# A change to a kernel

A Trainium2 kernel in raw Bass. Each change is traced through the code before it is run; then its result is given, and at the end why.

## The inputs

From the reference program:

~~~python
kernel_name = 'mk_vit_tower_postln_d1_tok_img768_r4_0e045a'
~~~

The reference program's inputs, by name, type and shape:

~~~text
x: float32 [64, 3, 224, 224]
L0_tok_W: float32 [192, 768]
L0_attn_log_slope: float32 [12]
L0_attn_Wq: float32 [192, 192]
L0_attn_Wk: float32 [192, 192]
L0_attn_Wv: float32 [192, 192]
L0_attn_Wo: float32 [192, 192]
L0_attn_Wg1: float32 [192, 16]
L0_attn_Wg2: float32 [16, 192]
L0_attn_ln_w: float32 [192]
L0_attn_ln_b: float32 [192]
L0_ffn_slots: float32 [64, 192]
L0_ffn_scale: float32 [64]
L0_ffn_fc1_weight: float32 [64, 192, 768]
L0_ffn_fc1_bias: float32 [64, 768]
L0_ffn_fc2_weight: float32 [64, 768, 192]
L0_ffn_fc2_bias: float32 [64, 192]
L0_ffn_norm_weight: float32 [192]
~~~

## The kernel

This version passes the check below. Parts that the changes do not touch are left out, as marked.

~~~python
from contextlib import ExitStack
import concourse.bass as bass
from concourse import mybir
F32 = mybir.dt.float32
F32R = mybir.dt.float32r
ALU = mybir.AluOpType
ACT = mybir.ActivationFunctionType
AX = mybir.AxisListType.X
NB, C_IN, IMG, PATCH = 64, 3, 224, 16
GRID = IMG // PATCH
TOK = GRID * GRID
T = TOK // 2
PT = 2 * TOK
NP = NB // 2
D = 192
KP = PATCH * PATCH * C_IN // 128
G = D // 2
H = 12
HD = D // H
HA = 8
HB = H - HA
DA, DB = HA * HD, HB * HD
# ... lines 23 to 28 left out
S = 64
# ... lines 30 to 50 left out
LG_AT = 2 * D
def vit_tower(nc, xT, W, Wq, Wk, Wv, Wo, Wg1, Wg2, log_slope, row_slope, ln_w, ln_b, slots, scale, fc1, fc1b, fc2, fc2b,
# ... lines 53 to 58 left out
    with ExitStack() as ctx:
        def sb(name, shape):
            return ctx.enter_context(nc.sbuf_tensor(name, shape, F32))
        def sb_r(name, shape):
            return ctx.enter_context(nc.sbuf_tensor(name, shape, F32R))
        def sem(name):
            return ctx.enter_context(nc.semaphore(name))
        ps = ctx.enter_context(nc.psum_tensor("ps", [128, 8, BANK], F32))
# ... lines 67 to 69 left out
        ident = sb("ident", [128, 128])
# ... lines 71 to 74 left out
        def placer(at):
            at = [at]
            def place(name, shape, dtype=F32):
                size = 4
# ... lines 79 to 93 left out
        kA, kB = place("kA", [128, PT]), place("kB", [128, TOK])
# ... lines 95 to 131 left out
        hb = sb("hb", [T, 4, D])
        t2 = sb("t2", [T, 4, D])
        gn = sb("gn", [T, 4, D])
        h2 = sb("h2", [T, 4, D])
        xn = sb("xn", [T, 4, D])
        tokT = sb("tokT", [G, 2, PT])
        slT = sb("slT", [G, 2, S])
# ... lines 139 to 143 left out
        lnw, lnb, nw = sb("lnw", [T, D]), sb("lnb", [T, D]), sb("nw", [T, D])
        slst = sb("slst", [S, 4])
        st1, mv1 = sb("st1", [T, 4, 6]), sb("mv1", [T, 4, 2])
        st2, mv2 = sb("st2", [T, 4, 6]), sb("mv2", [T, 4, 2])
# ... lines 148 to 159 stand in the diff
        cst = sb("cst", [128, TOK])
        st3, mv3 = sb("st3", [T, DEEP, 4, 6]), sb("mv3", [T, DEEP, 4, 2])
        rstd3, nb3 = sb("rstd3", [T, DEEP, 4]), sb("nb3", [T, DEEP, 4])
# ... lines 163 to 175 left out
        kt_mm, kts_rdy, s_mm, s_sb = sem("kt_mm"), sem("kts_rdy"), sem("s_mm"), sem("s_sb")
        w_split, tables = sem("w_split"), sem("tables")
        zh_rdy, zl_rdy = sem("zh_rdy"), sem("zl_rdy")
        g_mm, g_sb = sem("g_mm"), sem("g_sb")
        q_mm, q_sb = sem("q_mm"), sem("q_sb")
# ... lines 181 to 183 left out
        val_mm, pv_mm, og_sb = sem("val_mm"), sem("pv_mm"), sem("og_sb")
# ... lines 185 to 187 left out
        t1_rdy, t2_rdy = sem("t1_rdy"), sem("t2_rdy")
        mv2_rdy, ra_rdy = sem("mv2_rdy"), sem("ra_rdy")
        ve1_rdy, ve2_rdy, ve4_rdy, nrb_rdy = sem("ve1_rdy"), sem("ve2_rdy"), sem("ve4_rdy"), sem("nrb_rdy")
# ... lines 191 to 199 stand in the diff
        dt_mm, DT_sb = sem("dt_mm"), sem("DT_sb")
        y_mm, y_sb, yT_mm, yT_sb = sem("y_mm"), sem("y_sb"), sem("yT_mm"), sem("yT_sb")
        cb_mm, cb_sb, comb_stored = sem("cb_mm"), sem("cb_sb"), sem("comb_stored")
# ... lines 203 to 229 left out
        def phase3(eng, step):
            for n in range(DEEP):
                step(n, n, 0)
# ... lines 233 to 238 stand in the diff
        @block.sync
        def _(sp):
# ... lines 241 to 253 left out
            for at in (D, D + ZL):
                sp.dma_start(wqst[:, :, at:at + RANK], Wg1).then_inc(qk_loaded, 16)
# ... lines 256 to 264 left out
            def store_comb(j):
                sp.wait_ge(cb_sb, j + 1)
                sp.dma_start(comb_dram[j], cst[:, :]).then_inc(comb_stored, 16)
# ... lines 268 to 323 left out
            def load_y2(u0, u1, p0, p1, there):
                for a in range(2):
                    rows = slice(64 * a + 2 * u0, 64 * a + 2 * u1)
# ... lines 327 to 346 left out
        def _(pool):
# ... lines 348 to 359 left out
            pool.affine_select(out=mask[:, :], in_=mask[:, :], compare_op=ALU.is_ge, fill=0.0, base=0,
                               pattern=[[-HD, HA]], channel_multiplier=1).then_inc(mask_st, 1)
            pool.wait_ge(mask_st, 2)
            pool.affine_select(out=mask[:, :], in_=mask[:, :], compare_op=ALU.is_ge, fill=0.0, base=HD - 1,
                               pattern=[[HD, HA]], channel_multiplier=-1).then_inc(mask_st, 1)
# ... lines 365 to 380 left out
            def slot_norms():
                pool.wait_ge(sl_st, 1)
                pool.tensor_tensor(slst[:, 1:2], slst[:, 0:1], expo[0:S, 1, 0:1], ALU.pow).then_inc(sl_st, 1)
                pool.wait_ge(sl_st, 2)
                pool.tensor_scalar(slst[:, 1:2], slst[:, 1:2], EPS, None, ALU.max).then_inc(sl_st, 1)
            def step(i, c, d, e, f, more):
                low_h(i, 0)
                if at_start(i):
                    causal_decays()
# ... lines 390 to 401 stand in the diff
                qa = qA[:, :, :].rearrange("p b (a c m) -> p b a c m", a=2, c=2)[:, :, :, 1]
                pool.tensor_tensor(qd[:, 0:2], qa[:, 0], qa[:, 1], ALU.add).then_inc(qs_rdy, 1)
                pool.wait_ge(q_sb, 2 * i + 2)
                pool.tensor_tensor(qd[:, 2], qB[:, 0, T:TOK], qB[:, 1, T:TOK], ALU.add).then_inc(qs_rdy, 1)
                pool.wait_ge(qs_rdy, 2 * i + 1)
                pool.tensor_tensor(qd[:, 0:2], qd[:, 0:2], qdec[:, 0].unsqueeze(1).to_broadcast([128, 2, T]),
                                   ALU.mult).then_inc(qd_rdy, 1)
                pool.wait_ge(qs_rdy, 2 * i + 2)
                pool.tensor_tensor(qd[:, 2], qd[:, 2], qdec[:, 1], ALU.mult).then_inc(qd_rdy, 1)
# ... lines 411 to 421 left out
            def inverse_norms(j):
                pool.wait_ge(nrm_rdy, j + 1)
                pool.tensor_tensor(invn[:, :], nrm[:, :], expo[0:T, 0], ALU.pow).then_inc(invn_rdy, 1)
# ... lines 425 to 430 left out
            def token_scales(j):
                pool.wait_ge(mv2_rdy, 4 * j + 4)
                pool.tensor_tensor(ve2[:, 0], mv2[:, :, 1], expo[0:T, 3], ALU.add).then_inc(ve2_rdy, 1)
                pool.tensor_scalar(ve2[:, 1], mv2[:, :, 1], 1.0 + EPS, EPS * EPS, ALU.mult, ALU.add)\
                    .then_inc(ve2_rdy, 1)
                pool.wait_ge(ve2_rdy, 2 * j + 2)
                if not (isinstance(j, int) and j == 0):
# ... lines 438 to 450 stand in the diff
                if not (isinstance(j, int) and j == 0):
                    pool.wait_ge(cb_mm, j)
                pool.tensor_tensor(Cn[:, :, :], Ec[:, :, :], crec[:, :].unsqueeze(2).to_broadcast([T, 4, S]),
                                   ALU.mult).then_inc(Cn_rdy, 1)
            phase1(pool, step)
            one, last = NP - 2, NP - 1
# ... lines 457 to 467 stand in the diff
            def slot_step(u, n, v):
                if not (isinstance(u, int) and u < 2):
# ... lines 470 to 481 left out
            def bias(p, n):
# ... lines 483 to 498 left out
        def _(act):
            act.wait_ge(slopes_loaded, 32)
            act.wait_ge(dist_st, 4)
            def decays(heads):
                for h in heads:
                    c = h if h < HA else HA + h
                    act.activation(dec[:, h, :], dist[:, :], ACT.Exp, scale=slope[:, c:c + 1]).then_inc(dec_exp, 1)
            def round_x(i, k):
                act.wait_ge(x_loaded, 16 * i + 16)
                c = slice(k * KP // 2, (k + 1) * KP // 2)
                act.activation(xh[:, c], x_sb[:, c], ACT.Copy).then_inc(xh_rdy, 1)
# ... lines 510 to 513 left out
            act.activation(kdec[:, :], slope[:, :], ACT.Exp, scale=left[:, 0:1]).then_inc(tables, 1)
            for g in range(2):
                act.activation(qdec[:, g], steps[:, :], ACT.Exp, scale=rslope[:, g:g + 1]).then_inc(tables, 1)
            act.wait_ge(parity_rdy, 2)
            act.wait_ge(zeroed, 2)
            def use_table(func):
                act.activation(warm[:, 1:2], warm[:, 0:1], func)
            def step(i, c, d, e, f, more):
                if c:
                    for g, n in enumerate((slice(0, PT), slice(PT, COLS))):
                        act.wait_ge(og_sb, 2 * i - 1 + g)
                        act.activation(ogh[:, n], og[:, n], ACT.Copy).then_inc(ogh_rdy, 1)
                if d:
                    second_norm(i - 2)
# ... lines 528 to 541 stand in the diff
                act.activation(kA[:, :], ps[:, K_AT[0], 0:PT], ACT.Silu).then_inc(k_sb, 1)
                act.wait_ge(q_mm, 2 * i + 1)
                act.activation(qA[:, 0], ps[:, Q_AT[0], 0:PT], ACT.Silu, scale=parity[:, 0:1])
                act.activation(qA[:, 1], ps[:, Q_AT[0], 0:PT], ACT.Silu, scale=parity[:, 1:2]).then_inc(q_sb, 1)
                turned_v(i, 0)
                act.wait_ge(q_mm, 2 * i + 2)
                act.activation(zs[0:GZ, :], ps[DB:DB + GZ, Q_AT[1], 0:PT], ACT.Copy).then_inc(zh_rdy, 1)
# ... lines 549 to 554 left out
                for a in range(2):
                    for b in range(2):
                        last = act.activation(qB[DB * a:DB * a + DB, b],
# ... lines 558 to 567 stand in the diff
                act.activation(gt[:, 0:PT], ps[:, 0, 0:PT], ACT.Tanh, scale=0.5).then_inc(g_sb, 1)
                act.wait_ge(g_mm, 2 * i + 2)
                for a in range(2):
# ... lines 571 to 583 stand in the diff
                src = ps[0:T, V_AT[a], 0:2 * D].rearrange("p (j q d) -> p j q d", q=2, d=HD)
                act.activation(dst[:, :, 0:4:3, :], src, ACT.Silu).then_inc(v_sb, 1)
            def squares(j):
                for t in range(4):
                    act.wait_ge(gn_rdy, 4 * j + t + 1)
                    act.activation(ysq[:, t], gn[0:T, t], ACT.Square, accum_out=ss[:, t:t + 1]).then_inc(ss_rdy, 1)
            def second_norm(j):
# ... lines 591 to 593 left out
                for t in range(4):
                    act.activation(h2[0:T, t], t2[0:T, t], ACT.Identity, scale=ra[:, 0, t:t + 1],
                                   bias=mur[:, t:t + 1]).then_inc(h2_rdy, 1)
            def turned_h(i):
                act.wait_ge(hT_mm, 2 * i + 1)
                act.activation(hT[:, 0], ps[:, 0, 0:PT], ACT.Copy).then_inc(hT_sb, 1)
                act.wait_ge(hT_sb, i + 1)
# ... lines 601 to 655 stand in the diff
                    .then_inc(gelu_rdy, 1)
                if not (isinstance(u, int) and u == 0):
# ... lines 658 to 663 left out
            def out_step(p, n, w):
# ... lines 665 to 668 left out
                for t in range(4):
                    act.activation(o_sb[:, n, t], res[:, n, t], ACT.Identity,
                                   bias=nb3[:, n, t:t + 1], scale=rstd3[:, n, t:t + 1]).then_inc(o_rdy, 1)
# ... lines 672 to 675 left out
        def _(dve):
            dve.memset(ident[:, :], 0.0).then_inc(ident_st, 1)
# ... lines 678 to 685 left out
            dve.tensor_copy(zs[:, :].rearrange("p (a n) -> p a n", a=2), vpad[0:ZK, 0:2, 0:TOK]).then_inc(zeroed, 1)
            dve.wait_ge(mask_st, 3)
            for b in range(2):
                dve.reduce_sum(parity[:, b:b + 1], mask[:, b:HA:2], AX).then_inc(parity_rdy, 1)
            dve.wait_ge(ident_st, 2)
            dve.tensor_tensor(pick[:, :], ident[:, 0:S], ident[:, S:128], ALU.add).then_inc(pick_sum, 1)
# ... lines 692 to 746 left out
            def first_norm(j, x):
# ... lines 748 to 754 left out
                for t in tiles(x):
                    dve.scalar_tensor_tensor(t2[0:T, t], product_of(t), mv1[:, t, 0:1], lnw[:, :],
                                             ALU.subtract, ALU.mult).then_inc(t1_rdy, 1)
            def residual(j, x):
                dve.wait_ge(rstd1_rdy, 2 * j + x + 1)
                for a, t in enumerate(tiles(x)):
                    dve.wait_ge(t1_rdy, 4 * j + 2 * x + a + 1)
                    dve.scalar_tensor_tensor(t2[0:T, t], t2[0:T, t], rstd1[:, t:t + 1], hb[0:T, t],
                                             ALU.mult, ALU.add).then_inc(t2_rdy, 1)
# ... lines 764 to 770 left out
            def tokens(j):
# ... lines 772 to 778 stand in the diff
                                             ALU.subtract, ALU.mult).then_inc(gn_rdy, 1)
            def token_norms(j):
                dve.wait_ge(ss_rdy, 4 * j + 4)
                dve.wait_ge(ra_rdy, j + 1)
                dve.tensor_tensor(nra[:, :], ss[:, :], amp, ALU.mult).then_inc(nra_rdy, 1)
                dve.wait_ge(nra_rdy, j + 1)
                dve.tensor_tensor(nrb[:, :], nra[:, :], amp, ALU.mult).then_inc(nrb_rdy, 1)
                dve.wait_ge(nrb_rdy, j + 1)
                dve.tensor_scalar(nrm[:, :], nrb[:, :], EPS * EPS, None, ALU.max).then_inc(nrm_rdy, 1)
# ... lines 788 to 796 stand in the diff
                    dve.tensor_tensor(hT[64 * x:64 * x + 64, 1], ps[0:64, 1, 0:PT], kA[0:64, :],
# ... lines 798 to 808 left out
            def gated(i, g):
                c = slice(0, PT) if g == 0 else slice(PT, COLS)
                dve.wait_ge(pv_mm, 2 * i + g + 1)
# ... lines 812 to 833 stand in the diff
            def token_sums(j):
                dve.wait_ge(Ec_rdy, j + 1)
                dve.reduce_sum(csum[:, :], Ec[:, :, :], AX).then_inc(csum_rdy, 1)
                dve.wait_ge(csum_rdy, j + 1)
                dve.reciprocal(crec[:, :], csum[:, :]).then_inc(crec_rdy, 1)
            def step(i, c, d, e, f, more):
# ... lines 840 to 846 left out
                if isinstance(i, int) and i == 1:
                    slots_kept()
                if d:
# ... lines 850 to 870 stand in the diff
                if c:
# ... lines 872 to 881 left out
                    dve.wait_ge(tables, 3)
# ... lines 883 to 913 stand in the diff
            mean_shifts(one)
# ... lines 915 to 942 stand in the diff
                dve.wait_ge(tr_mm, u + 1)
                dve.tensor_copy(hgT[:, :, :].rearrange("p (x j) b -> p x (j b)", x=2), ps[:, 2:4, 0:FH])\
                    .then_inc(hgT_rdy, 1)
                if not (isinstance(u, int) and u < Y2):
# ... lines 947 to 967 left out
            def shift(p, n):
                dve.wait_ge(rstd3_rdy, p + 1)
                dve.scalar_tensor_tensor(nb3[:, n], mv3[:, n, :, 0], -1.0, rstd3[:, n],
                                         ALU.mult, ALU.mult).then_inc(nb3_rdy, 1)
# ... lines 972 to 974 left out
        def _(pe):
            pe.wait_ge(ident_st, 2)
            def idle_products(bank, count):
                for _ in range(count):
                    pe.matmul(ps[:, bank, 0:128], ident[:, :], ident[:, :], start=True, stop=True)
            def product(out, hi, lo, x_hi, x_lo, start, stop):
                pe.matmul(out, hi, x_lo, start=start, stop=False)
                pe.matmul(out, lo, x_hi, start=False, stop=False)
# ... lines 983 to 989 stand in the diff
                        if bank == Q_AT[1]:
# ... lines 991 to 996 stand in the diff
                    for w, h in ((hi, hTl), (lo, hTh), (hi, hTh)):
                        for g, (bank, m) in enumerate(zip(banks, groups)):
                            rows = slice(64 * g, 64 * g + 64)
                            last = w is hi and h is hTh
                            mm = pe.matmul(ps[0:m.stop - m.start, bank, 0:PT], w[rows, 1, m], h[rows, 1],
                                           start=False, stop=last)
                            if last:
                                mm.then_inc(done, 1)
# ... lines 1005 to 1011 left out
            def gate(i):
                pe.wait_ge(q_sb, 2 * i + 2)
                pe.wait_ge(zl_rdy, i + 1)
                pe.matmul(ps[:, 0, 0:PT], gw[:, 0:DA], zs[:, :], start=True, stop=True).then_inc(g_mm, 1)
                pe.matmul(ps[0:DB, 1, 0:PT], gw[:, DA:D], zs[:, :], start=True, stop=True).then_inc(g_mm, 1)
# ... lines 1017 to 1022 left out
            def project_out(j, x):
# ... lines 1024 to 1030 left out
                for o, w in ((ogh, wol), (ogl, woh), (ogh, woh)):
                    for a in range(2):
                        rows = slice(DB * a, DB * a + DB)
                        mm = pe.matmul(ps[0:T, SC_AT + 2 * x + a, 0:D], o[rows, n], w[rows, 1],
                                       start=False, stop=(o is ogh and w is woh))
                mm.then_inc(wo_mm, 1)
# ... lines 1037 to 1044 stand in the diff
                            pe.wait_ge(xl0_rdy, k - KP // 2 + 1)
                        else:
                            pe.wait_ge(xl_rdy, KP * i + k + 1)
                        mm = product(ps[:, 0, 0:PT], wh[:, k], wl[:, k], xh[:, k], xl[:, k], k == 0, k == KP - 1)
# ... lines 1049 to 1052 left out
            def scores(i, k, c):
                if k == 0:
                    pe.wait_ge(k_sb, 2 * i + 1)
                    pe.wait_ge(q_sb, 2 * i + 1)
# ... lines 1057 to 1059 left out
                for mt in range(2):
                    n = slice(k * TOK + mt * T, k * TOK + mt * T + T) if k < 2 else slice(mt * T, mt * T + T)
                    for r in range(4):
                        rows = slice(32 * r, 32 * r + 32)
                        keys, queries = (kA, qA) if k < 2 else (kB, qB)
                        mm = pe.matmul(ps[0:T, SC_AT + r, mt * TOK:(mt + 1) * TOK].rearrange("p (b n) -> p b n", b=2),
                                       keys[rows, n], queries[rows, :, n], start=True, stop=True)
                mm.then_inc(sc_mm, 1)
# ... lines 1068 to 1075 stand in the diff
                    for r in range(4):
                        a, pair = (x, r) if x < 2 else (r // 2, HA // 2 + r % 2)
                        v = vpad[:, 2 * a].rearrange("p (j q d) -> p j q d", q=4, d=HD)
                        mm = pe.matmul(ps[32 * r:32 * r + 32, 7, 2 * HD * x:2 * HD * x + 2 * HD]
# ... lines 1080 to 1083 left out
            def values(i, k):
                if k == 0:
                    pe.wait_ge(kts_rdy, i + 1)
# ... lines 1087 to 1089 left out
                for mt in range(2):
                    for odd in range(2):
                        for r in range(4):
                            a, h = (k, 2 * r + odd) if k < 2 else (r // 2, HA + 2 * (r % 2) + odd)
                            at = (a * TOK if k < 2 else 0) + mt * T
# ... lines 1095 to 1102 left out
            def carried(i, g):
                for x in ((0, 1), (2,))[g]:
                    for r in range(4):
                        rows, at = slice(32 * r, 32 * r + 32), (x * TOK if x < 2 else 0) + T
                        mm = pe.matmul(ps[rows, 6 + g, at:at + T], state[rows, x], qd[rows, x],
                                       start=False, stop=(x > 0))
                mm.then_inc(pv_mm, 1)
            def slot_inputs_turned(j, bank, at):
                pe.wait_ge(y_sb, j + 1)
                pe.transpose(ps[:, bank, at:at + 2 * S], ysb[:, 0:128], ident[:, :])
                for odd in range(2):
                    mm = pe.matmul(ps[64 * odd:64 * odd + 64, bank, at + 2 * S:at + 3 * S], ysb[:, 128:D],
                                   ident[:, odd:128:2], start=True, stop=True)
                mm.then_inc(yT_mm, 1)
# ... lines 1117 to 1156 stand in the diff
                    pe.wait_ge(hT_sb, i + 1)
                    for t in range(4):
                        at = (t % 2) * D
                        mm = pe.transpose(ps[0:T, 6 + t // 2, at:at + 128], hT[:, 0, t * T:(t + 1) * T], ident[:, :])
                    mm.then_inc(ht_mm, 1)
                else:
                    pe.wait_ge(hx_rdy, 2 * i + 2)
                    for mt in range(2):
                        for a in range(2):
                            rows, at, n = slice(64 * a, 64 * a + 64), mt * D + 128, (2 * a + mt) * T
                            mm = pe.matmul(ps[0:T, 6 + a, at:at + 64], hT[rows, 1, n:n + T],
                                           ident[rows, rows], start=True, stop=True)
            def step(i, c, d, e, f, more):
                embed(i, 0, c, e)
                if isinstance(i, int) and i == 1:
# ... lines 1172 to 1189 stand in the diff
                    pe.wait_ge(w_split, 12)
                rows_of_v(i, 0)
                rows_of_v(i, 1)
                h_turned(i, 0)
# ... lines 1194 to 1269 stand in the diff
            def fc2_pair(u, n):
                pe.wait_ge(hgT_rdy, u + 1)
                if not (isinstance(u, int) and u < 2):
                    pe.wait_ge(y2st_rdy, u - 1)
                for k in range(FJ):
                    for s in range(2):
                        at = 64 * half_of(s, k // 3)
# ... lines 1277 to 1279 left out
            def slot_step(u, n, v):
# ... lines 1281 to 1290 left out
                for x in range(2):
                    f = slice(x * FH, (x + 1) * FH)
# ... lines 1293 to 1298 stand in the diff
                        at, half = 64 * half_of(s, x), slice(64 * s, 64 * s + 64)
                        mm = pe.matmul(ps[at:at + 64, x, 0:FH], yT1[half, u], w1v[n][half, 2, f],
# ... lines 1301 to 1328 left out
def kernel(**inputs):
# ... lines 1330 to 1334 left out
    def rows(w):
# ... lines 1336 to 1370 left out
~~~

## The check

Each version is built for the chip and then run in the instruction-level simulator with its race detector on. The run must end, and the outputs must be finite and agree with the reference within bounds. A version can fail by a data race, a semaphore race, a deadlock, NaN or inf, wrong values, a read of memory that it has not written, or a refusal by the build. The simulator fills memory that was never written with NaN and refuses most reads of bytes that still belong to an earlier tile.

## Change 1, to the kernel above

~~~diff
--- before.py
+++ after.py
@@ -148,12 +148,13 @@
         rstd1, ve1, ve2, ra = sb("rstd1", [T, 4]), sb("ve1", [T, 4]), sb("ve2", [T, 2, 4]), sb("ra", [T, 2, 4])
         rstd2, amp, mur = ra[:, 0], ra[:, 1], sb("mur", [T, 4])
         ss, nra, nrb, nrm, invn, cosc = (sb(n, [T, 4]) for n in ("ss", "nra", "nrb", "nrm", "invn", "cosc"))
+        size, size_last = sb("size", [T, 4]), sb("size_last", [T, 4])
         expo = sb("expo", [128, 4, 4])
         ve = sb("ve", [128, DEEP, 4])
         Es = sb("Es", [128, TOK])
         lneg, lsum, lrec = (sb(n, [128, 1]) for n in ("lneg", "lsum", "lrec"))
         DT = sb("DT", [T, 2, 128])
-        Lt, Lc, Ec, Cn = (sb(n, [T, 4, S]) for n in ("Lt", "Lc", "Ec", "Cn"))
+        Lc, Ec, Cn = (sb(n, [T, 4, S]) for n in ("Lc", "Ec", "Cn"))
         cmx, csum, crec = (sb(n, [T, 4]) for n in ("cmx", "csum", "crec"))
         ysb, ysq = sb("ysb", [128, D]), sb("ysq", [T, 4, D])
         warm = sb("warm", [1, 2])
@@ -191,9 +192,10 @@
         mur_rdy = sem("mur_rdy")
         h2_rdy, gn_rdy, xn_rdy, ss_rdy = sem("h2_rdy"), sem("gn_rdy"), sem("xn_rdy"), sem("ss_rdy")
         nra_rdy, nrm_rdy, invn_rdy, cosc_rdy = (sem(n) for n in ("nra_rdy", "nrm_rdy", "invn_rdy", "cosc_rdy"))
+        size_rdy = sem("size_rdy")
         h2_stored = sem("h2_stored")
         tokT_mm, tokT_sb = sem("tokT_mm"), sem("tokT_sb")
-        lg_mm, Lt_rdy, lneg_rdy = sem("lg_mm"), sem("Lt_rdy"), sem("lneg_rdy")
+        lg_mm, lg_sb, lneg_rdy = sem("lg_mm"), sem("lg_sb"), sem("lneg_rdy")
         Es_rdy, lrec_rdy = sem("Es_rdy"), sem("lrec_rdy")
         lt_mm, cmx_rdy, Lc_rdy, Ec_rdy = (sem(n) for n in ("lt_mm", "cmx_rdy", "Lc_rdy", "Ec_rdy"))
         csum_rdy, crec_rdy, Cn_rdy = sem("csum_rdy"), sem("crec_rdy"), sem("Cn_rdy")
@@ -233,6 +235,7 @@
             with eng.Fori(1, NP // DEEP) as w:
                 for n in range(DEEP):
                     step(DEEP * w + n, n, w)
+        CB_AT = 3 * S
         def at_start(w):
             return isinstance(w, int) and w == 0
         block = ctx.enter_context(nc.Block())
@@ -390,12 +393,12 @@
                 if c:
                     first_norm(i - 1, 0)
                 if d:
-                    scaled_tokens(i - 2)
+                    inverse_norms(i - 2)
                 low_h(i, 1)
                 if c:
                     first_norm(i - 1, 1)
                 if d:
-                    inverse_norms(i - 2)
+                    unit_tokens(i - 2)
                 if more:
                     split_x(i + 1, range(KP // 2))
                 pool.wait_ge(q_sb, 2 * i + 1)
@@ -438,13 +441,12 @@
                     pool.wait_ge(cosc_rdy, j)
                 pool.tensor_tensor(ra[:, :, :], ve2[:, :, :], expo[0:T, 0].unsqueeze(1).to_broadcast([T, 2, 4]),
                                    ALU.pow).then_inc(ra_rdy, 1)
-            def scaled_tokens(j):
-                pool.wait_ge(ra_rdy, j + 1)
-                pool.wait_ge(gn_rdy, 4 * j + 4)
+            def unit_tokens(j):
+                pool.wait_ge(cosc_rdy, j + 1)
                 if not (isinstance(j, int) and j == 0):
                     pool.wait_ge(y_mm, j)
                 for t in range(4):
-                    pool.tensor_tensor(xn[0:T, t], gn[0:T, t], amp[:, t:t + 1].to_broadcast([T, D]), ALU.mult)\
+                    pool.tensor_tensor(xn[0:T, t], gn[0:T, t], cosc[:, t:t + 1].to_broadcast([T, D]), ALU.mult)\
                         .then_inc(xn_rdy, 1)
             def combine_weights(j):
                 pool.wait_ge(crec_rdy, j + 1)
@@ -457,11 +459,10 @@
             first_norm(last, 0)
             inverse_norms(one)
             first_norm(last, 1)
-            scaled_tokens(one)
+            unit_tokens(one)
             token_scales(last)
+            inverse_norms(last)
             combine_weights(one)
-            inverse_norms(last)
-            scaled_tokens(last)
             combine_weights(last)
             pool.wait_ge(bias1_rdy, 2)
             pool.wait_ge(pick_sum, 1)
@@ -528,14 +529,13 @@
                 turned_h(i)
                 if d:
                     squares(i - 2)
-                if d:
-                    act.wait_ge(tokT_mm, i - 1)
-                    act.activation(tokT[:, :, :], ps[0:G, 6:8, 0:PT], ACT.Copy).then_inc(tokT_sb, 1)
                 act.wait_ge(hT_mm, 2 * i + 2)
                 act.activation(kA[0:64, :], ps[64:128, 1, 0:PT], ACT.Copy).then_inc(hlo_sb, 1)
                 use_table(ACT.Silu)
                 act.wait_ge(hx_rdy, 2 * i + 2)
                 act.activation(hTh[:, 1], hT[:, 1], ACT.Copy).then_inc(hTh_rdy, 1)
+                if e:
+                    slot_inputs_scaled(i - 3)
                 if more:
                     round_x(i + 1, 0)
                 act.wait_ge(k_mm, 2 * i + 1)
@@ -558,10 +558,11 @@
                                               ps[0:DB, Q_AT[1], a * TOK:(a + 1) * TOK],
                                               ACT.Silu, scale=parity[0:DB, b:b + 1])
                 last.then_inc(q_sb, 1)
+                if d:
+                    token_rows(i - 2)
                 if e:
-                    combine_kept(i - 3, 0, f)
-                if more:
-                    round_x(i + 1, 1)
+                    slot_inputs_kept(i - 3, 1, 0)
+                    combine_kept(i - 3, 1, f)
                 if c:
                     act.wait_ge(og_sb, 2 * i)
                 act.wait_ge(g_mm, 2 * i + 1)
@@ -571,13 +572,21 @@
                     last = act.activation(gt[DB * a:DB * a + DB, PT:COLS], ps[0:DB, 1, a * TOK:(a + 1) * TOK],
                                           ACT.Tanh, scale=0.5)
                 last.then_inc(g_sb, 1)
+                if more:
+                    round_x(i + 1, 1)
                 if d:
                     use_table(ACT.Exp)
+                    logits_kept(i - 2)
                     slot_exponentials(i - 2)
-                    if e:
-                        slot_inputs_kept(i - 3, 1, 0)
-                    dispatch(i - 2)
                     token_exponentials(i - 2)
+            def token_rows(j):
+                act.wait_ge(tokT_mm, j + 1)
+                act.activation(tokT[:, :, :], ps[0:G, 6:8, 0:PT], ACT.Copy).then_inc(tokT_sb, 1)
+            def logits_kept(j):
+                act.wait_ge(lg_mm, j + 1)
+                if not (isinstance(j, int) and j == 0):
+                    act.wait_ge(dt_mm, j)
+                act.activation(Es[:, :], ps[:, 0, 0:TOK], ACT.Copy).then_inc(lg_sb, 1)
             def turned_v(i, a):
                 act.wait_ge(v_mm, 2 * i + a + 1)
                 dst = vpad[:, 2 * a:2 * a + 2].rearrange("p t (j q d) -> p (t j) q d", q=4, d=HD)
@@ -601,55 +610,52 @@
                 act.activation(hTh[:, 0], hT[:, 0], ACT.Copy).then_inc(hTh_rdy, 1)
             def slot_exponentials(j):
                 act.wait_ge(lneg_rdy, j + 1)
-                act.activation(Es[:, :], ps[:, 0, 0:TOK], ACT.Exp, bias=lneg[:, 0:1],
+                act.wait_ge(lt_mm, j + 1)
+                act.activation(Es[:, :], Es[:, :], ACT.Exp, bias=lneg[:, 0:1],
                                accum_out=lsum[:, 0:1]).then_inc(Es_rdy, 1)
             def token_exponentials(j):
                 act.wait_ge(Lc_rdy, j + 1)
                 act.activation(Ec[:, :, :], Lc[:, :, :], ACT.Exp).then_inc(Ec_rdy, 1)
-            def dispatch(j):
-                act.wait_ge(dt_mm, j + 1)
-                act.activation(DT[:, :, :], ps[0:T, 0, 0:256].rearrange("p (c s) -> p c s", c=2),
-                               ACT.Copy).then_inc(DT_sb, 1)
+            def slot_inputs_scaled(j):
                 act.wait_ge(lrec_rdy, j + 1)
                 act.wait_ge(y_mm, j + 1)
-                act.activation(ysb[:, :], ps[:, 1, 0:D], ACT.Identity, scale=lrec[:, 0:1]).then_inc(y_sb, 1)
+                act.activation(ysb[:, :], ps[:, 7, 0:D], ACT.Identity, scale=lrec[:, 0:1]).then_inc(y_sb, 1)
             def combine_kept(j, bank, again):
                 if again:
                     act.wait_ge(comb_stored, 16 * j)
                 act.wait_ge(cb_mm, j + 1)
-                act.activation(cst[:, :], ps[:, bank, 0:TOK], ACT.Copy).then_inc(cb_sb, 1)
+                act.activation(cst[:, :], ps[:, bank, CB_AT:CB_AT + TOK], ACT.Copy).then_inc(cb_sb, 1)
             def slot_inputs_kept(j, bank, at):
                 act.wait_ge(yT_mm, j + 1)
                 for dst, c in ((yT0, slice(at, at + 2 * S)), (yT1, slice(at + 2 * S, at + 3 * S))):
                     act.activation(dst[:, :, :].rearrange("x s (a p) -> x a s p", a=2)[:, :, :, j],
                                    ps[:, bank, c].rearrange("x (a s) -> x a s", a=2), ACT.Copy).then_inc(yT_sb, 1)
             phase1(act, step)
-            def token_rows(j):
-                act.wait_ge(tokT_mm, j + 1)
-                act.activation(tokT[:, :, :], ps[0:G, 6:8, 0:PT], ACT.Copy).then_inc(tokT_sb, 1)
             one, last = NP - 2, NP - 1
             for g, n in enumerate((slice(0, PT), slice(PT, COLS))):
                 act.wait_ge(og_sb, 2 * last + 1 + g)
                 act.activation(ogh[:, n], og[:, n], ACT.Copy).then_inc(ogh_rdy, 1)
             second_norm(one)
             squares(one)
+            slot_inputs_scaled(one - 1)
+            slot_inputs_kept(one - 1, 1, 0)
+            combine_kept(one - 1, 1, True)
             token_rows(one)
-            slot_inputs_kept(one - 1, 0, TOK)
-            combine_kept(one - 1, 0, True)
-            use_table(ACT.Exp)
+            logits_kept(one)
             slot_exponentials(one)
-            dispatch(one)
-            slot_inputs_kept(one, 5, 0)
             token_exponentials(one)
             squares(last)
+            slot_inputs_scaled(one)
+            slot_inputs_kept(one, 5, 0)
             token_rows(last)
+            combine_kept(one, 4, True)
+            logits_kept(last)
+            slot_exponentials(last)
+            token_exponentials(last)
+            slot_inputs_scaled(last)
+            slot_inputs_kept(last, 5, 0)
             second_norm(last)
-            combine_kept(one, 4, True)
-            slot_exponentials(last)
-            dispatch(last)
-            token_exponentials(last)
-            slot_inputs_kept(last, 5, 0)
-            combine_kept(last, 4, True)
+            combine_kept(last, 6, True)
             def slot_step(u, n, v):
                 act.wait_ge(fc1_mm, u + 1)
                 act.activation(hg[:, :].rearrange("p (x f) -> p x f", x=2), ps[:, 0:2, 0:FH], ACT.Gelu)\
@@ -772,7 +778,6 @@
                 dve.wait_ge(mv2_rdy, 4 * j + 4)
                 if not (isinstance(j, int) and j == 0):
                     dve.wait_ge(xn_rdy, 4 * j)
-                    dve.wait_ge(tokT_mm, j)
                     dve.wait_ge(ss_rdy, 4 * j)
                 for t in range(4):
                     dve.scalar_tensor_tensor(gn[0:T, t], t2[0:T, t], mv2[:, t, 0:1], nw[:, :],
@@ -788,9 +793,21 @@
             def mean_shifts(j):
                 dve.wait_ge(ra_rdy, j + 1)
                 dve.scalar_tensor_tensor(mur[:, :], mv2[:, :, 0], -1.0, rstd2, ALU.mult, ALU.mult).then_inc(mur_rdy, 1)
-            def cosine_scales(j):
+            def cosine_scales(j, norms):
                 dve.wait_ge(invn_rdy, j + 1)
+                if not (isinstance(j, int) and j == 0):
+                    dve.wait_ge(xn_rdy, 4 * j)
                 dve.tensor_tensor(cosc[:, :], amp, invn[:, :], ALU.mult).then_inc(cosc_rdy, 1)
+                dve.tensor_tensor(norms[:, :], nrm[:, :], invn[:, :], ALU.mult).then_inc(size_rdy, 1)
+            def dispatch_scaled(j, norms):
+                dve.wait_ge(dt_mm, j + 1)
+                dve.wait_ge(size_rdy, j + 1)
+                if not (isinstance(j, int) and j == 0):
+                    dve.wait_ge(y_mm, j)
+                dve.tensor_tensor(DT[:, :, :].rearrange("p k (a s) -> p k a s", a=2),
+                                  ps[0:T, 6, 0:256].rearrange("p (k a s) -> p k a s", k=2, a=2),
+                                  norms[:, :].rearrange("p (a k) -> p k a", a=2).unsqueeze(3)
+                                  .to_broadcast([T, 2, 2, S]), ALU.mult).then_inc(DT_sb, 1)
             def summed_h(i):
                 dve.wait_ge(hlo_sb, i + 1)
                 for x in range(2):
@@ -812,22 +829,16 @@
                 dve.wait_ge(g_sb, 2 * i + g + 1)
                 dve.scalar_tensor_tensor(og[:, c], gt[:, c], 1.0, ps[:, 6 + g, 0:(PT, TOK)[g]],
                                          ALU.add, ALU.mult).then_inc(og_sb, 1)
-            def cosines(j):
-                dve.wait_ge(lg_mm, j + 1)
-                dve.wait_ge(cosc_rdy, j + 1)
-                lg = ps[0:T, 6:8, LG_AT:LG_AT + 2 * S].rearrange("p x (t s) -> p x t s", s=S)
-                dve.tensor_tensor(Lt[:, :, :].rearrange("p (t x) s -> p x t s", x=2), lg,
-                                  cosc[:, :].rearrange("p (x t) -> p x t", x=2).unsqueeze(3)
-                                  .to_broadcast([T, 2, 2, S]), ALU.mult).then_inc(Lt_rdy, 1)
             def shifted_logits(j):
-                dve.wait_ge(Lt_rdy, j + 1)
-                dve.reduce_max(cmx[:, :], Lt[:, :, :], AX).then_inc(cmx_rdy, 1)
+                dve.wait_ge(lt_mm, j + 1)
+                lt = ps[0:T, 1, 0:4 * S].rearrange("p (t s) -> p t s", s=S)
+                dve.reduce_max(cmx[:, :], lt, AX).then_inc(cmx_rdy, 1)
                 dve.wait_ge(cmx_rdy, j + 1)
-                dve.tensor_tensor(Lc[:, :, :], Lt[:, :, :], cmx[:, :].unsqueeze(2).to_broadcast([T, 4, S]),
+                dve.tensor_tensor(Lc[:, :, :], lt, cmx[:, :].unsqueeze(2).to_broadcast([T, 4, S]),
                                   ALU.subtract).then_inc(Lc_rdy, 1)
             def slot_maxima(j):
-                dve.wait_ge(lt_mm, j + 1)
-                dve.reduce_max(lneg[:, :], ps[:, 0, 0:TOK], AX, negate=True).then_inc(lneg_rdy, 1)
+                dve.wait_ge(lg_sb, j + 1)
+                dve.reduce_max(lneg[:, :], Es[:, :], AX, negate=True).then_inc(lneg_rdy, 1)
             def slot_sums(j):
                 dve.wait_ge(Es_rdy, j + 1)
                 dve.reciprocal(lrec[:, :], lsum[:, :]).then_inc(lrec_rdy, 1)
@@ -850,21 +861,23 @@
                     tokens(i - 2)
                 if c:
                     first_norm(i - 1, 0)
+                if e:
+                    dispatch_scaled(i - 3, size)
+                if d:
+                    token_norms(i - 2)
+                if c:
                     residual(i - 1, 0)
                 summed_h(i)
                 if at_start(i):
                     value_weights()
                 if c:
                     residual_statistics(i - 1, 0)
+                if d:
+                    cosine_scales(i - 2, size)
                 if c:
                     first_norm(i - 1, 1)
-                if d:
-                    token_norms(i - 2)
-                if c:
                     residual(i - 1, 1)
                     residual_statistics(i - 1, 1)
-                if d:
-                    cosine_scales(i - 2)
                 dve.wait_ge(zh_rdy, i + 1)
                 dve.tensor_tensor(zs[ZT:ZK, :], ps[DB:DB + RANK, Q_AT[1], 0:PT], zs[0:RANK, :].bitcast(F32),
                                   ALU.subtract).then_inc(zl_rdy, 1)
@@ -883,31 +896,27 @@
                 decay(i, 0)
                 dve.wait_ge(kt_mm, i + 1)
                 dve.tensor_tensor(kts[:, :].rearrange("p (h d) -> p h d", d=HD),
-                                  ps[0:T, 6, 0:2 * D].rearrange("p (h d) -> p h d", d=HD),
+                                  ps[0:T, 0, 0:2 * D].rearrange("p (h d) -> p h d", d=HD),
                                   kdec[:, :].unsqueeze(2).to_broadcast([T, 2 * H, HD]),
                                   ALU.mult).then_inc(kts_rdy, 1)
-                if d:
-                    cosines(i - 2)
                 decay(i, 1)
-                if d:
-                    slot_maxima(i - 2)
                 dve.wait_ge(s_mm, i + 1)
                 dve.tensor_tensor(state[:, :, :].rearrange("p x (q d) -> p x q d", d=HD),
                                   ps[:, 7, 0:6 * HD].rearrange("p (x q d) -> p x q d", q=2, d=HD),
                                   parity[:, :].unsqueeze(1).unsqueeze(3).to_broadcast([128, 3, 2, HD]),
                                   ALU.mult).then_inc(s_sb, 1)
                 decay(i, 2)
-                if d:
-                    slot_sums(i - 2)
                 if at_start(i):
                     output_weights()
                 gated(i, 0)
                 if d:
+                    slot_maxima(i - 2)
                     shifted_logits(i - 2)
                 gated(i, 1)
                 if at_start(i):
                     slot_rows()
                 if d:
+                    slot_sums(i - 2)
                     token_sums(i - 2)
             phase1(dve, step)
             one, last = NP - 2, NP - 1
@@ -915,28 +924,32 @@
             for g, n in enumerate((slice(0, PT), slice(PT, COLS))):
                 dve.wait_ge(ogh_rdy, 2 * last + 1 + g)
                 dve.tensor_tensor(ogl[:, n], og[:, n], ogh[:, n].bitcast(F32), ALU.subtract).then_inc(ogl_rdy, 1)
+            dispatch_scaled(one - 1, size)
             tokens(one)
             first_norm(last, 0)
             token_norms(one)
             first_norm(last, 1)
             residual(last, 0)
-            cosine_scales(one)
-            cosines(one)
+            cosine_scales(one, size)
             residual(last, 1)
             residual_statistics(last, 0)
             residual_statistics(last, 1)
+            tokens(last)
             slot_maxima(one)
-            tokens(last)
+            shifted_logits(one)
             slot_sums(one)
-            shifted_logits(one)
             token_norms(last)
+            dispatch_scaled(one, size)
             mean_shifts(last)
             token_sums(one)
-            cosine_scales(last)
-            cosines(last)
+            cosine_scales(last, size_last)
+            dve.wait_ge(cosc_rdy, NP)
+            for t in range(4):
+                dve.tensor_scalar(hb[0:T, t], gn[0:T, t], cosc[:, t:t + 1], None, ALU.mult).then_inc(xn_rdy, 1)
             slot_maxima(last)
             shifted_logits(last)
             slot_sums(last)
+            dispatch_scaled(last, size_last)
             token_sums(last)
             def slot_step(u, n, v):
                 m = n % Y2
@@ -983,7 +996,7 @@
                 return pe.matmul(out, hi, x_hi, start=False, stop=stop)
             KEYS = (K_AT, wkh, wkl, (slice(0, DA), slice(DA, D)), k_mm)
             QUERIES = (Q_AT, wqh, wql, (slice(0, DA), slice(DA, D + GZ)), q_mm)
-            def projected(i):
+            def projected(i, e):
                 pe.wait_ge(hTl_rdy[0], i + 1)
                 for banks, hi, lo, groups, done in (KEYS, QUERIES):
                     for bank, m in zip(banks, groups):
@@ -991,6 +1004,8 @@
                             pe.wait_ge(hx_rdy, 2 * i + 2)
                         product(ps[0:m.stop - m.start, bank, 0:PT], hi[:, 0, m], lo[:, 0, m], hTh[:, 0], hTl[:, 0],
                                 True, False)
+                if e:
+                    pe.wait_ge(y_sb, i - 2)
                 h_turned(i, 1)
                 pe.wait_ge(hTl_rdy[1], i + 1)
                 for banks, hi, lo, groups, done in (KEYS, QUERIES):
@@ -1037,8 +1052,8 @@
             def embed(i, g, c, e):
                 if c:
                     pe.wait_ge(g_sb, 2 * i - 1 + g)
-                if e and g == 1:
-                    pe.wait_ge(y_sb, i - 2)
+                if e:
+                    pe.wait_ge((lg_sb, Lc_rdy)[g], i - 2)
                 for k in range(KP):
                     if g == 0:
                         if at_start(i) and k >= KP // 2:
@@ -1068,8 +1083,8 @@
             def keys_turned(i):
                 pe.wait_ge(k_sb, 2 * i + 2)
                 for a in range(2):
-                    pe.transpose(ps[0:T, 6, a * DA:(a + 1) * DA], kA[:, a * TOK:a * TOK + T], ident[:, :])
-                pe.transpose(ps[0:T, 6, 2 * DA:2 * D], kB[:, 0:T], ident[:, :]).then_inc(kt_mm, 1)
+                    pe.transpose(ps[0:T, 0, a * DA:(a + 1) * DA], kA[:, a * TOK:a * TOK + T], ident[:, :])
+                pe.transpose(ps[0:T, 0, 2 * DA:2 * D], kB[:, 0:T], ident[:, :]).then_inc(kt_mm, 1)
             def states(i):
                 pe.wait_ge(kts_rdy, i + 1)
                 for x in range(3):
@@ -1117,40 +1132,38 @@
             def combine_turned(j, bank):
                 pe.wait_ge(Cn_rdy, j + 1)
                 for k in range(2):
-                    mm = pe.transpose(ps[:, bank, k * T:(k + 1) * T], Cn[:, 2 * k:2 * k + 2, :], ident[0:T, 0:T])
+                    mm = pe.transpose(ps[:, bank, CB_AT + k * T:CB_AT + (k + 1) * T], Cn[:, 2 * k:2 * k + 2, :], ident[0:T, 0:T])
                 mm.then_inc(cb_mm, 1)
-            def token_features(j):
-                pe.wait_ge(gn_rdy, 4 * j + 4)
+            def token_features(j, rows):
+                pe.wait_ge(xn_rdy, 4 * j + 4)
                 for t in range(4):
                     for k in range(2):
-                        mm = pe.transpose(ps[0:G, 6 + k, t * T:(t + 1) * T], gn[0:T, t, k * G:(k + 1) * G],
+                        mm = pe.transpose(ps[0:G, 6 + k, t * T:(t + 1) * T], rows[0:T, t, k * G:(k + 1) * G],
                                           ident[0:T, 0:T])
                 mm.then_inc(tokT_mm, 1)
-            def logits(j):
+            def logits(j, a):
                 pe.wait_ge(tokT_sb, j + 1)
-                for t in range(4):
-                    at = LG_AT + S * (t % 2)
-                    for k in range(2):
-                        mm = pe.matmul(ps[0:T, 6 + t // 2, at:at + S], tokT[0:G, k, t * T:(t + 1) * T], slT[:, k, :],
-                                       start=(k == 0), stop=(k == 1))
-                mm.then_inc(lg_mm, 1)
+                for k in range(2):
+                    mm = pe.matmul(ps[64 * a:64 * a + 64, 0, 0:TOK], slT[:, k, :], tokT[0:G, k, a * TOK:(a + 1) * TOK],
+                                   start=(k == 0), stop=(k == 1))
+                if a:
+                    mm.then_inc(lg_mm, 1)
             def logits_turned(j):
-                pe.wait_ge(Lt_rdy, j + 1)
+                pe.wait_ge(lg_sb, j + 1)
                 for k in range(2):
-                    mm = pe.transpose(ps[:, 0, k * T:(k + 1) * T], Lt[0:T, 2 * k:2 * k + 2, :], ident[0:T, 0:T])
+                    mm = pe.transpose(ps[0:T, 1, 128 * k:128 * k + 128], Es[:, k * T:(k + 1) * T], ident[:, :])
                 mm.then_inc(lt_mm, 1)
             def dispatch_turned(j):
                 pe.wait_ge(Es_rdy, j + 1)
                 for k in range(2):
-                    mm = pe.transpose(ps[0:T, 0, 128 * k:128 * k + 128], Es[:, k * T:(k + 1) * T], ident[:, :])
+                    mm = pe.transpose(ps[0:T, 6, 128 * k:128 * k + 128], Es[:, k * T:(k + 1) * T], ident[:, :])
                 mm.then_inc(dt_mm, 1)
-            def slot_inputs(j):
-                pe.wait_ge(xn_rdy, 4 * j + 4)
+            def slot_inputs(j, rows):
                 pe.wait_ge(DT_sb, j + 1)
                 for k in range(2):
                     for a in range(2):
-                        mm = pe.matmul(ps[64 * a:64 * a + 64, 1, 0:D], DT[:, k, 64 * a:64 * a + 64],
-                                       xn[0:T, 2 * a + k], start=(k == 0), stop=(k == 1))
+                        mm = pe.matmul(ps[64 * a:64 * a + 64, 7, 0:D], DT[:, k, 64 * a:64 * a + 64],
+                                       rows[0:T, 2 * a + k], start=(k == 0), stop=(k == 1))
                 mm.then_inc(y_mm, 1)
             def h_turned(i, k):
                 if k == 0:
@@ -1172,18 +1185,18 @@
                     slots_turned()
                 if c:
                     project_out(i - 1, 0)
-                if d:
-                    token_features(i - 2)
+                if e:
+                    dispatch_turned(i - 3)
                 embed(i, 1, c, e)
                 if c:
                     project_out(i - 1, 1)
+                if e:
+                    slot_inputs(i - 3, xn)
                 if at_start(i):
                     pe.wait_ge(w_split, 8)
                 if c:
                     pe.wait_ge(t1_rdy, 4 * i - 2)
-                if d:
-                    pe.wait_ge(tokT_sb, i - 1)
-                projected(i)
+                projected(i, e)
                 if c:
                     pe.wait_ge(t1_rdy, 4 * i)
                 if at_start(i):
@@ -1194,76 +1207,85 @@
                 scores(i, 0, c)
                 pe.wait_ge(hb_sb, i + 1)
                 if d:
-                    logits(i - 2)
+                    token_features(i - 2, xn)
                 keys_turned(i)
                 if e:
-                    combine_turned(i - 3, 0)
+                    pe.wait_ge(zl_rdy, i + 1)
+                    pe.wait_ge(q_sb, 2 * i + 2)
+                    slot_inputs_turned(i - 3, 1, 0)
+                    combine_turned(i - 3, 1)
                 scores(i, 1, c)
+                pe.wait_ge(kts_rdy, i + 1)
                 if e:
+                    pe.wait_ge(yT_sb, 2 * i - 4)
                     pe.wait_ge(cb_sb, i - 2)
                 gate(i)
                 if d:
-                    pe.wait_ge(Lt_rdy, i - 1)
+                    pe.wait_ge(tokT_sb, i - 1)
                 values(i, 0)
                 states(i)
                 if d:
                     pe.wait_ge(g_sb, 2 * i + 1)
-                    logits_turned(i - 2)
+                    logits(i - 2, 0)
                 scores(i, 2, c)
+                if d:
+                    logits(i - 2, 1)
                 carried_ready(i)
                 values(i, 1)
-                if e:
+                carried(i, 0)
+                if d:
                     pe.wait_ge(g_sb, 2 * i + 2)
-                    slot_inputs_turned(i - 3, 1, 0)
-                carried(i, 0)
-                if d:
-                    dispatch_turned(i - 2)
+                    logits_turned(i - 2)
                 values(i, 2)
-                if d:
-                    pe.wait_ge(g_sb, 2 * i + 2)
-                    if e:
-                        pe.wait_ge(yT_sb, 2 * i - 4)
-                    slot_inputs(i - 2)
                 carried(i, 1)
             def drain():
                 one, last = NP - 2, NP - 1
-                idle_products(0, 8)
+                pe.wait_ge(og_sb, 2 * NP)
+                dispatch_turned(one - 1)
+                idle_products(0, 7)
                 project_out(last, 0)
-                token_features(one)
+                slot_inputs(one - 1, xn)
                 project_out(last, 1)
-                combine_turned(one - 1, 0)
-                slot_inputs_turned(one - 1, 0, TOK)
-                logits(one)
-                idle_products(1, 6)
+                pe.wait_ge(Lc_rdy, one)
+                combine_turned(one - 1, 1)
+                slot_inputs_turned(one - 1, 1, 0)
+                idle_products(0, 6)
+                token_features(one, xn)
+                idle_products(0, 4)
+                logits(one, 0)
+                logits(one, 1)
+                pe.wait_ge(t1_rdy, 4 * NP)
+                idle_products(2, 2)
+                pe.wait_ge(yT_sb, 2 * one)
                 pe.wait_ge(cb_sb, one)
-                pe.wait_ge(yT_sb, 2 * one)
                 logits_turned(one)
-                idle_products(1, 8)
+                idle_products(2, 5)
                 dispatch_turned(one)
-                idle_products(1, 2)
-                slot_inputs(one)
-                pe.wait_ge(t1_rdy, 4 * NP)
+                idle_products(2, 2)
+                slot_inputs(one, xn)
+                idle_products(2, 2)
                 slot_inputs_turned(one, 5, 0)
-                idle_products(2, 8)
-                token_features(last)
+                idle_products(2, 3)
+                token_features(last, hb)
                 idle_products(2, 4)
-                logits(last)
+                logits(last, 0)
+                logits(last, 1)
                 combine_turned(one, 4)
-                idle_products(2, 2)
+                pe.wait_ge(Lc_rdy, one + 1)
                 logits_turned(last)
                 idle_products(2, 6)
                 dispatch_turned(last)
                 idle_products(2, 2)
-                slot_inputs(last)
+                slot_inputs(last, hb)
+                idle_products(2, 4)
                 pe.wait_ge(yT_sb, 2 * last)
                 slot_inputs_turned(last, 5, 0)
-                pe.wait_ge(cb_sb, last)
-                combine_turned(last, 4)
+                idle_products(2, 6)
             idle_products(7, 18)
             pe.wait_ge(w_split, 4)
             phase1(pe, step)
             drain()
-            pe.wait_ge(cb_sb, NP)
+            pe.wait_ge(cb_sb, NP - 1)
             pe.wait_ge(yT_sb, 2 * NP)
             def half_of(s, x):
                 return s if x == 0 else 1 - s
@@ -1293,6 +1315,8 @@
                     for s in range(2):
                         at = 64 * half_of(s, x)
                         pe.matmul(ps[at:at + 64, x, 0:FH], y_u[:, u, s], w1v[n][:, s, f], start=False, stop=False)
+                if start:
+                    combine_turned(NP - 1, 6)
                 for x in range(2):
                     f = slice(x * FH, (x + 1) * FH)
                     for s in range(2):
~~~

### Trace

1. Hunks in order.
- Buffers: `size`, `size_last` [T,4] added, `Lt` removed. Semaphores: `size_rdy` added, `Lt_rdy` becomes `lg_sb`. `CB_AT = 3 * S` = 192.
- Pool: `scaled_tokens` becomes `unit_tokens` (xn = gn*cosc), after `inverse_norms`; drain reordered.
- Act: `logits_kept` copies bank 0 to `Es`; `dispatch` is split, with `slot_inputs_scaled` reading bank 7; `token_rows`, `slot_inputs_kept(…,1,0)` and `combine_kept(…,1)` move; drain reordered, last combine in bank 6.
- DVE: `tokens` loses `tokT_mm`; `cosine_scales` writes `size`; `dispatch_scaled` reads bank 6; `cosines` is gone; `shifted_logits` reads bank 1; `slot_maxima` reads `Es`; kts reads bank 0; the last rows go to `hb`.
- PE: embed waits change; `keys_turned` uses bank 0; logits use bank 0, their transposes bank 1, dispatch bank 6, y bank 7; combine is at column 192; step and drain are reordered; `combine_turned(NP - 1, 6)` goes into the first slot step.

2. Space and shapes. `Lt` freed 1024 bytes per partition and the new tiles take 32. T = 98, TOK = 196, PT = 392. Combine columns are 192 to 388, logits 196 columns, y 192: all inside 512. Each DVE operation has one PSUM input, and GpSimd gets none.

3. Is the arithmetic still the same? Old xn was gn*amp and is now gn*amp*invn. The dispatch weight is multiplied by nrm*invn, the inverse of invn if the exponent is -1/2. `"p (a k) -> p k a"` picks tile 2a+k, the tile in `rows[0:T, 2 * a + k]`. The logit transpose puts slot s of half a, tile k at column 128k+64a+s, so its t index is 2k+a, the order in which `Cn[:, 2 * k:2 * k + 2, :]` is read. Values agree.

4. `Es` has three writers and readers. For j = 1, `logits_kept` waits `dt_mm` 1, so transposes of j = 0 have read it. `slot_maxima` waits `lg_sb`; the in-place exponential waits `lneg_rdy` j+1 and `lt_mm` j+1, covering both readers. At step i, `dispatch_turned(i - 3)` comes early on PE and brings `dt_mm` to i-2, the value Act needs. In drain `dispatch_turned(one - 1)` gives `one`. No cycle.

5. `cosc`, `size`, `xn`. `cosine_scales` waits `xn_rdy` 4j before replacing cosc. `size` is read by `dispatch_scaled(i - 3, size)` before DVE rewrites it, and DVE's own wait for `nra_rdy` in `token_norms(i - 2)` between the two covers that read; `dispatch_scaled` waits `size_rdy` j+1. `unit_tokens(j)` waits `y_mm` j, after PE read old xn both for features and y. `tokens(j)` waits `xn_rdy` 4j, so gn is free, and PE no longer reads gn.

6. The last rows: DVE writes `hb` and increments `xn_rdy`, which Pool also increments. `cosine_scales(last)` waits `xn_rdy` 4*last, Pool's final count, so the two incrementers are ordered. The gn it reads was written by DVE; `token_norms(last)` waited `ss_rdy` 4*NP, which Act raised after `gn_rdy`. `hb` was last read by `residual(last, 1)`, earlier on DVE, and DVE's own wait for `cosc_rdy` NP covers that read. Other readers of `hb`, if any, are left out.

7. Single buffers. `ysb`: Act's next write waits `y_mm`, after PE's previous `slot_inputs_turned`. `DT`: `y_mm` j. `lrec`: the next `slot_sums` waits `Es_rdy`, after Act's scaling. `Ec`: Act waited `cb_mm` in `combine_kept` before the next `token_exponentials`. `Lc`: DVE waited `Ec_rdy` in `token_sums`.

8. Banks 0, 6, 7 in a step. Bank 0: `keys_turned` is read by kts, PE waits `kts_rdy` before `gate`, `g_sb` 2i+1 before `logits`, and `embed` waits `lg_sb` i-2. Bank 6: `slot_inputs` waits `DT_sb` before later PE writes. Bank 7: `projected` waits `y_sb` i-2 before `h_turned(i, 1)`. `token_features` is read by Act, and `values` follows `tokT_sb` i-1.

9. Bank 1 in a step, i = 3. PE waits `zl_rdy` 4 and `q_sb` 8, then `slot_inputs_turned(0, 1, 0)` writes columns 0 to 192 on all four quadrants, and its last matmul raises `yT_mm` to 1. PE goes straight on to `combine_turned(0, 1)`, whose only wait is `Cn_rdy` 1, raised by Pool independently of Act. It transposes into `ps[:, 1, 192:388]`, 128 partitions.

10. Act, after `token_rows(1)`, runs `slot_inputs_kept(0, 1, 0)`, whose only wait is `act.wait_ge(yT_mm, j + 1)`, and reads `ps[:, 1, 0:192]`. Does anything make this read wait for `cb_mm` 1? That wait stands in `combine_kept`, the call after it. Does anything make PE wait for `yT_sb`? `pe.wait_ge(yT_sb, 2 * i - 4)` stands after `scores(i, 1, c)`, behind the combine transposes. So Act's read and PE's write of bank 1 are unordered. The columns are disjoint, but the bank and quadrants are the same. The Trainium skill's PSUM page says that two engines on one bank and quadrant at once collide even at disjoint columns, with no stall.

11. Is it only formal? Once q_sb is raised, Act spends roughly 186 + 0.833*784 ns, about 0.84 µs, in `token_rows`, while PE runs the turns of y and then the two of Cn. The margin is small, and no semaphore holds it. A middle trip, i = 10, has the same lines; each step from 3 on repeats it.

12. The drain differs: `combine_turned(one - 1, 1)` comes first and `slot_inputs_turned(one - 1, 1, 0)` second, so `yT_mm` there covers both. The old drain had that order in bank 0 too. Only the step has it reversed within one bank. Before, the step used banks 0 and 1 for the two.

13. Rest of the drain. `logits_turned(one)` follows `yT_sb` and `cb_sb`. `token_features(last, hb)` follows `y_sb` through `slot_inputs_turned(one, 5, 0)`. `combine_turned(one, 4)` precedes `logits_turned(last)`, so Act can pass `combine_kept(one, 4, True)`. DVE's `tokens(last)` needs `unit_tokens(one)`, reachable. No cycle in the printed part.

14. `combine_turned(NP - 1, 6)`: bank 6 was last read before `DT_sb`, which PE waited. Act's `combine_kept(last, 6, True)` precedes its gelu, which gates `hgT_rdy` and so fc2. Whether SP would hold slot weights behind the last `store_comb` is in left-out lines.

15. Weighing. Data flow, counts and shapes close. What does not close is step 10, a bank shared by an Act read and a PE write with no order, from i = 3. If the detector judges by bank and quadrant, it will report this first. If it judges by bytes or only by simulated overlap, the `token_rows` delay may hide it and the version passes. The likeliest failure is a data race in bank 1, held with moderate confidence.

Verdict before the run: it fails with a data race (chance of passing: 48 in 100).

### Result

The version failed with a data race.

~~~text
PsumBankConflict: PSUM bank conflict (core 0): Activation READ(ps) and the earlier PE WRITE(ps) both use PSUM bank 1, partitions 0-31, and nothing orders them: the earlier instruction is PE instruction #783 and engine Activation is only synchronized with PE instructions through #781.
Prior Instruction I-3634 :  PE Matmult out=[dt.float32@ps_set+802:[[4096, 128], [1, 98]]] in=[dt.float32@ident_set:[[128, 98], [1, 98]], dt.float32@Cn_set+128:[[256, 98], [1, 128]]] start_tensor_calc=True stop_tensor_calc=True is_transpose=True tile_size=(128, 128) tile_position=(0, 0)  update:S[cb_mm]++1
Current Instruction I-1174 : ACT Activation wait:S[yT_mm]>=1 out=[dt.float32@yT0_set:[[4096, 128], [32, 2], [64, 64]]] in=[dt.float32@ps_set+512:[[4096, 128], [1, 128]], 0, 1, 0] func=ActivationFunctionType.Copy  update:S[yT_sb]++1
~~~

## Trying a fix

Step 10 found it: PE's #783, the second `Cn` transpose at column 802 - 512 = 290 of bank 1, against Act's read at offset 512, whose `yT_mm` wait reaches only #781. Issuing `combine_turned` first makes that count cover both writers; the drain already does so.

~~~diff
--- before.py
+++ after.py
@@ -1213,6 +1213,6 @@
                     pe.wait_ge(zl_rdy, i + 1)
                     pe.wait_ge(q_sb, 2 * i + 2)
+                    combine_turned(i - 3, 1)
                     slot_inputs_turned(i - 3, 1, 0)
-                    combine_turned(i - 3, 1)
                 scores(i, 1, c)
                 pe.wait_ge(kts_rdy, i + 1)
~~~

With the two calls exchanged, `yT_mm` is raised by the last write of bank 1, so both of Act's copies follow both groups, and `gate` still waits `yT_sb` and `cb_sb`. `Cn_rdy` is awaited a little earlier, but it comes from the previous trip's token exponentials and needs nothing of these turns. No count or space changes. The main risk is another race or an ordering fault in left-out lines that this early failure hid. Chance of passing: 80 in 100.

The patched version passed the check.

The pass confirms that, with `combine_turned` first, nothing the check tests fails; the patched version was not run on a chip. It cures the fault by order alone, with no new wait. Given up is the overlap of Act's `slot_inputs_kept` with the `Cn` transposes, and the turns of `ysb` now also stand behind `Cn_rdy`. The change itself is kept whole. The printed drain needs no such mend.

## Why change 1 failed

The case is decided by the rule that two engines using one PSUM bank and quadrant must be ordered, even at disjoint columns; it comes from the skill's PSUM page. Before the change the step's combine turn went to bank 0 and the slot inputs to bank 1, so a wait for `yT_mm` alone was enough.

On a chip an overlap raises `PSUM_COLLISION` and corrupts the read. Whether these timings overlap is not run.

The trace in hindsight. The forecast was right. Steps 9 and 10 decided it, and they hold, but step 9's "independently of Act" is too broad: `Cn_rdy` 1 follows Act's earlier `token_exponentials(0)` through `Ec_rdy`, `csum_rdy` and `crec_rdy`, and is independent only of Act's later read of bank 1. Step 4's "three writers and readers" of `Es` is a miscount: `logits_kept` and the in-place exponential write it, and `slot_maxima`, `logits_turned`, the exponential and `dispatch_turned` read it. The waits that step 4 names are in the code. The result settles step 15's doubt: the checker objects to a shared bank although the columns are disjoint. Step 11's 186 + 0.833*784 is about 839 ns, but its "margin is small" is a guess, since PE's time and the arrival of `Cn_rdy` are not counted. Steps 6 and 14 left other readers of `hb` and SP's store order to left-out lines. No second fault was named, and none showed when the patched version passed. The patch gives the step the drain order that step 12 describes.

To carry over. When two PE results are moved into one PSUM bank with a semaphore each, check each read by another engine against every PE write to that bank and quadrant, even if the columns are disjoint, and order the two: for example, the semaphore that the reader waits on is raised by that write or by a later PE matmul or transpose, or PE waits for the read before it writes.
